# xDeepFM forward pass in raw Bass: PSUM placement of the last deep layer and the output row, and the wait on the dense input

A Trainium2 kernel in raw Bass, reviewed for correctness before it was run.

## The reference

~~~python
import numpy as np
import jax
import jax.numpy as jnp
def _softmax(x, axis=-1):
    return jax.nn.softmax(x, axis=axis)
def _gelu(x):
    return jax.nn.gelu(x, approximate=True)
def _silu(x):
    return jax.nn.silu(x)
def _sigmoid(x):
    return jax.nn.sigmoid(x)
def _layernorm(x, axis=-1, eps=1e-05):
    m = jnp.mean(x, axis=axis, keepdims=True)
    v = jnp.var(x, axis=axis, keepdims=True)
    return (x - m) / jnp.sqrt(v + eps)
def _scatter_add(tgt, idx, src, axis=0):
    return tgt.at[idx].add(src)
def _segment_sum(src, seg, n):
    return jax.ops.segment_sum(src, seg, n)
kernel_name = 'mk_rec_standalone_d1_rec_r8_047c03'
def setup_inputs(seed: int=0):
    np.random.seed(seed)
    _w = jnp.asarray
    def _rec_inputs():
        import jax
        import jax.numpy as jnp
        _rk = jax.random.key(seed)
        r_dense = -0.000171701 + 0.999137 * jax.random.normal(jax.random.fold_in(_rk, 1), (512, 13), jnp.float32)
        r_sparse = jnp.stack([jax.random.randint(jax.random.fold_in(jax.random.fold_in(_rk, 2), 0), (512,), 0, 9998, jnp.int32), jax.random.randint(jax.random.fold_in(jax.random.fold_in(_rk, 2), 1), (512,), 2, 1250, jnp.int32), jax.random.randint(jax.random.fold_in(jax.random.fold_in(_rk, 2), 2), (512,), 9, 9998, jnp.int32), jax.random.randint(jax.random.fold_in(jax.random.fold_in(_rk, 2), 3), (512,), 2, 9995, jnp.int32), jax.random.randint(jax.random.fold_in(jax.random.fold_in(_rk, 2), 4), (512,), 1, 9995, jnp.int32), jax.random.randint(jax.random.fold_in(jax.random.fold_in(_rk, 2), 5), (512,), 1, 1250, jnp.int32), jax.random.randint(jax.random.fold_in(jax.random.fold_in(_rk, 2), 6), (512,), 0, 9999, jnp.int32), jax.random.randint(jax.random.fold_in(jax.random.fold_in(_rk, 2), 7), (512,), 0, 1250, jnp.int32), jax.random.randint(jax.random.fold_in(jax.random.fold_in(_rk, 2), 8), (512,), 5, 9997, jnp.int32), jax.random.randint(jax.random.fold_in(jax.random.fold_in(_rk, 2), 9), (512,), 1, 9999, jnp.int32), jax.random.randint(jax.random.fold_in(jax.random.fold_in(_rk, 2), 10), (512,), 1, 9995, jnp.int32), jax.random.randint(jax.random.fold_in(jax.random.fold_in(_rk, 2), 11), (512,), 2, 9997, jnp.int32), jax.random.randint(jax.random.fold_in(jax.random.fold_in(_rk, 2), 12), (512,), 1, 9999, jnp.int32), jax.random.randint(jax.random.fold_in(jax.random.fold_in(_rk, 2), 13), (512,), 2, 9995, jnp.int32), jax.random.randint(jax.random.fold_in(jax.random.fold_in(_rk, 2), 14), (512,), 6, 1250, jnp.int32), jax.random.randint(jax.random.fold_in(jax.random.fold_in(_rk, 2), 15), (512,), 0, 1250, jnp.int32), jax.random.randint(jax.random.fold_in(jax.random.fold_in(_rk, 2), 16), (512,), 1, 9997, jnp.int32), jax.random.randint(jax.random.fold_in(jax.random.fold_in(_rk, 2), 17), (512,), 2, 9996, jnp.int32), jax.random.randint(jax.random.fold_in(jax.random.fold_in(_rk, 2), 18), (512,), 4, 1250, jnp.int32), jax.random.randint(jax.random.fold_in(jax.random.fold_in(_rk, 2), 19), (512,), 3, 9993, jnp.int32), jax.random.randint(jax.random.fold_in(jax.random.fold_in(_rk, 2), 20), (512,), 2, 9993, jnp.int32), jax.random.randint(jax.random.fold_in(jax.random.fold_in(_rk, 2), 21), (512,), 2, 1250, jnp.int32), jax.random.randint(jax.random.fold_in(jax.random.fold_in(_rk, 2), 22), (512,), 6, 1250, jnp.int32), jax.random.randint(jax.random.fold_in(jax.random.fold_in(_rk, 2), 23), (512,), 0, 9999, jnp.int32), jax.random.randint(jax.random.fold_in(jax.random.fold_in(_rk, 2), 24), (512,), 4, 9999, jnp.int32), jax.random.randint(jax.random.fold_in(jax.random.fold_in(_rk, 2), 25), (512,), 0, 9999, jnp.int32)], axis=1)
        return (r_dense, r_sparse)
    r_dense, r_sparse = _rec_inputs()
    def _L0_rec_setup():
        import jax, jax.numpy as jnp
        import numpy as np
        B, M, V, E, ND = (512, 26, 1250, 32, 13)
        CIN_LAYERS = (128, 128)
        DEEP = (1024, 512, 256)
        DEEP_IN = M * E + ND
        CIN_CORES = sum((h - h // 2 for h in CIN_LAYERS))
        def _xdeepfm(sparse, dense, tables, lin_sparse_w, lin_dense_w, conv1_w, conv1_b, conv2_w, conv2_b, cin_w, cin_b, W1, b1, W2, b2, W3, b3, deep_w, deep_b, bias):
            feat_idx = jnp.arange(M)
            emb = tables[feat_idx, sparse]
            linear_out = lin_sparse_w[feat_idx, sparse].sum(-1) + dense @ lin_dense_w
            x0 = emb
            xk = emb
            res = []
            for w, bb in ((conv1_w, conv1_b), (conv2_w, conv2_b)):
                h = xk.shape[1]
                hp = jnp.einsum('bhd,bmd->bhmd', xk, x0).reshape(-1, h * M, E)
                xn = jax.nn.sigmoid(jnp.einsum('oi,bid->bod', w, hp) + bb[None, :, None])
                half = xn.shape[1] // 2
                xk = xn[:, :half]
                res.append(xn[:, half:])
            cin_feat = jnp.concatenate(res, axis=1).sum(-1)
            cin_out = (cin_feat @ cin_w + cin_b)[:, 0]
            deep_x = jnp.concatenate([emb.reshape(-1, M * E), dense], axis=-1)
            h1 = jnp.tanh(deep_x @ W1 + b1)
            h2 = jnp.tanh(h1 @ W2 + b2)
            h3 = jnp.tanh(h2 @ W3 + b3)
            deep_out = (h3 @ deep_w + deep_b)[:, 0]
            return linear_out + cin_out + deep_out + bias[0]
        key = jax.random.key(seed)
        ks = jax.random.split(key, 20)
        def n(k, shp, s=0.05):
            return jax.random.normal(k, shp, dtype=jnp.float32) * s
        inp = {}
        inp['sparse'] = jax.random.randint(ks[0], (B, M), 0, V)
        inp['dense'] = jax.random.normal(ks[1], (B, ND), dtype=jnp.float32)
        inp['tables'] = n(ks[2], (M, V, E))
        inp['lin_sparse_w'] = n(ks[3], (M, V))
        inp['lin_dense_w'] = n(ks[4], (ND,))
        inp['conv1_w'] = n(ks[5], (CIN_LAYERS[0], M * M))
        inp['conv1_b'] = jnp.zeros((CIN_LAYERS[0],), jnp.float32)
        inp['conv2_w'] = n(ks[6], (CIN_LAYERS[1], CIN_LAYERS[0] // 2 * M))
        inp['conv2_b'] = jnp.zeros((CIN_LAYERS[1],), jnp.float32)
        inp['cin_w'] = n(ks[7], (CIN_CORES, 1))
        inp['cin_b'] = jnp.zeros((1,), jnp.float32)
        dims = [DEEP_IN] + list(DEEP)
        inp['W1'] = n(ks[8], (dims[0], dims[1]))
        inp['b1'] = jnp.zeros((dims[1],), jnp.float32)
        inp['W2'] = n(ks[9], (dims[1], dims[2]))
        inp['b2'] = jnp.zeros((dims[2],), jnp.float32)
        inp['W3'] = n(ks[10], (dims[2], dims[3]))
        inp['b3'] = jnp.zeros((dims[3],), jnp.float32)
        inp['deep_w'] = n(ks[11], (dims[3], 1))
        inp['deep_b'] = jnp.zeros((1,), jnp.float32)
        inp['bias'] = jnp.zeros((1,), jnp.float32)
        return inp
    _L0_rec_all = _L0_rec_setup()
    _L0_rec_in = {k: v for k, v in _L0_rec_all.items() if k in ('tables', 'lin_sparse_w', 'lin_dense_w', 'conv1_w', 'conv1_b', 'conv2_w', 'conv2_b', 'cin_w', 'cin_b', 'W1', 'b1', 'W2', 'b2', 'W3', 'b3', 'deep_w', 'deep_b', 'bias')}
    del _L0_rec_all
    return {'r_dense': r_dense, 'r_sparse': r_sparse, 'L0_rec_tables': _L0_rec_in['tables'], 'L0_rec_lin_sparse_w': _L0_rec_in['lin_sparse_w'], 'L0_rec_lin_dense_w': _L0_rec_in['lin_dense_w'], 'L0_rec_conv1_w': _L0_rec_in['conv1_w'], 'L0_rec_conv1_b': _L0_rec_in['conv1_b'], 'L0_rec_conv2_w': _L0_rec_in['conv2_w'], 'L0_rec_conv2_b': _L0_rec_in['conv2_b'], 'L0_rec_cin_w': _L0_rec_in['cin_w'], 'L0_rec_cin_b': _L0_rec_in['cin_b'], 'L0_rec_W1': _L0_rec_in['W1'], 'L0_rec_b1': _L0_rec_in['b1'], 'L0_rec_W2': _L0_rec_in['W2'], 'L0_rec_b2': _L0_rec_in['b2'], 'L0_rec_W3': _L0_rec_in['W3'], 'L0_rec_b3': _L0_rec_in['b3'], 'L0_rec_deep_w': _L0_rec_in['deep_w'], 'L0_rec_deep_b': _L0_rec_in['deep_b'], 'L0_rec_bias': _L0_rec_in['bias']}
def reference(r_dense, r_sparse, L0_rec_tables, L0_rec_lin_sparse_w, L0_rec_lin_dense_w, L0_rec_conv1_w, L0_rec_conv1_b, L0_rec_conv2_w, L0_rec_conv2_b, L0_rec_cin_w, L0_rec_cin_b, L0_rec_W1, L0_rec_b1, L0_rec_W2, L0_rec_b2, L0_rec_W3, L0_rec_b3, L0_rec_deep_w, L0_rec_deep_b, L0_rec_bias):
    import jax
    import jax.numpy as jnp
    def _L0_rec_ref(sparse, dense, tables, lin_sparse_w, lin_dense_w, conv1_w, conv1_b, conv2_w, conv2_b, cin_w, cin_b, W1, b1, W2, b2, W3, b3, deep_w, deep_b, bias):
        import jax, jax.numpy as jnp
        import numpy as np
        B, M, V, E, ND = (512, 26, 1250, 32, 13)
        CIN_LAYERS = (128, 128)
        DEEP = (1024, 512, 256)
        DEEP_IN = M * E + ND
        CIN_CORES = sum((h - h // 2 for h in CIN_LAYERS))
        def _xdeepfm(sparse, dense, tables, lin_sparse_w, lin_dense_w, conv1_w, conv1_b, conv2_w, conv2_b, cin_w, cin_b, W1, b1, W2, b2, W3, b3, deep_w, deep_b, bias):
            feat_idx = jnp.arange(M)
            emb = tables[feat_idx, sparse]
            linear_out = lin_sparse_w[feat_idx, sparse].sum(-1) + dense @ lin_dense_w
            x0 = emb
            xk = emb
            res = []
            for w, bb in ((conv1_w, conv1_b), (conv2_w, conv2_b)):
                h = xk.shape[1]
                hp = jnp.einsum('bhd,bmd->bhmd', xk, x0).reshape(-1, h * M, E)
                xn = jax.nn.sigmoid(jnp.einsum('oi,bid->bod', w, hp) + bb[None, :, None])
                half = xn.shape[1] // 2
                xk = xn[:, :half]
                res.append(xn[:, half:])
            cin_feat = jnp.concatenate(res, axis=1).sum(-1)
            cin_out = (cin_feat @ cin_w + cin_b)[:, 0]
            deep_x = jnp.concatenate([emb.reshape(-1, M * E), dense], axis=-1)
            h1 = jnp.tanh(deep_x @ W1 + b1)
            h2 = jnp.tanh(h1 @ W2 + b2)
            h3 = jnp.tanh(h2 @ W3 + b3)
            deep_out = (h3 @ deep_w + deep_b)[:, 0]
            return linear_out + cin_out + deep_out + bias[0]
        return _xdeepfm(sparse, dense, tables, lin_sparse_w, lin_dense_w, conv1_w, conv1_b, conv2_w, conv2_b, cin_w, cin_b, W1, b1, W2, b2, W3, b3, deep_w, deep_b, bias)
    y = _L0_rec_ref(r_sparse, r_dense, L0_rec_tables, L0_rec_lin_sparse_w, L0_rec_lin_dense_w, L0_rec_conv1_w, L0_rec_conv1_b, L0_rec_conv2_w, L0_rec_conv2_b, L0_rec_cin_w, L0_rec_cin_b, L0_rec_W1, L0_rec_b1, L0_rec_W2, L0_rec_b2, L0_rec_W3, L0_rec_b3, L0_rec_deep_w, L0_rec_deep_b, L0_rec_bias)
    return y
_drawn_inputs = setup_inputs
def setup_inputs(seed=0):
    import zlib
    import numpy as np
    out = dict(_drawn_inputs(seed))
    spreads = {'L0_rec_conv1_b': (0.0, 0.408),
     'L0_rec_conv2_b': (0.0, 0.344),
     'L0_rec_b1': (0.0, 0.8),
     'L0_rec_b2': (0.0, 0.8),
     'L0_rec_b3': (0.0, 0.8)}
    factors = {'r_dense': 3.456,
     'L0_rec_tables': 8.0,
     'L0_rec_lin_sparse_w': 4.15,
     'L0_rec_lin_dense_w': 4.201,
     'L0_rec_conv1_w': 8.0,
     'L0_rec_conv2_w': 8.0,
     'L0_rec_W1': 2.767,
     'L0_rec_W3': 3.716,
     'L0_rec_deep_w': 2.828}
    for name, (base, spread) in spreads.items():
        noise = np.random.default_rng([zlib.crc32(name.encode()), seed]).standard_normal(out[name].shape)
        drawn = base * np.exp(spread * noise) if base else spread * noise
        out[name] = jnp.asarray(drawn.astype(out[name].dtype))
    for name, factor in factors.items():
        out[name] = (out[name] * factor).astype(out[name].dtype)
    return out
~~~

## The kernel before

This version deadlocked:

~~~text
DeadlockException: Deadlock detected!
simulate(): machine quiescent with 54 timeline(s) still parked — deadlock:
  core 0 I-1032: parked on SemWait { wait: SyncWait { sync_type: semaphore, id: 145, ant_name: Some("xt_hi_done"), wait_mode: sem_ge_imm, wait_value: Some(1), wait_reg: None }, receive_overhead_ns: 35 }
  core 0 I-1034: parked on DeviceAcquire { device: Engine { engine: Pool, component: WAIT_STAGE }, role: OTHER, parts: DeviceParts { mask: 65535, mode: 0 } }
  core 0 I-1036: parked on DeviceAcquire { device: Engine { engine: Pool, component: WAIT_STAGE }, role: OTHER, parts: DeviceParts { mask: 65535, mode: 0 } }
  core 0 I-1038: parked on DeviceAcquire { device: Engine { engine: Pool, component: WAIT_STAGE }, role: OTHER, parts: DeviceParts { mask: 65535, mode: 0 } }
  core 0 I-1040: parked on DeviceAcquire { device: Engine { engine: Pool, component: WAIT_STAGE }, role: OTHER, parts: DeviceParts { mask: 65535, mode: 0 } }
  core 0 I-1042: parked on DeviceAcquire { device: Engine { engine: Pool, component: WAIT_STAGE }, role: OTHER, parts: DeviceParts { mask: 65535, mode: 0 } }
  core 0 I-1044: parked on DeviceAcquire { device: Engine { engine: Pool, component: WAIT_STAGE }, role: OTHER, parts: DeviceParts { mask: 65535, mode: 0 } }
  core 0 I-1047: parked on DeviceAcquire { device: Engine { engine: Pool, component: WAIT_STAGE }, role: OTHER, parts: DeviceParts { mask: 65535, mode: 0 } }
[cut]
~~~

~~~python
from contextlib import ExitStack
import concourse.bass as bass
from concourse import mybir
F32 = mybir.dt.float32
F32R = mybir.dt.float32r
I32 = mybir.dt.int32
U32 = mybir.dt.uint32
ALU = mybir.AluOpType
ACT = mybir.ActivationFunctionType
AX = mybir.AxisListType
P = 128
B, M, V, E, ND = 512, 26, 1250, 32, 13
ROW = E + 1
HALF = 64
CH = 512
CB = CH // E
PB = 2 * CB
NPAIR = B // PB
GM = P // PB
NG = M // GM
ML = M - NG * GM
GJ = NG + 1
NPR = M * (M + 1) // 2
UT = 3
UK = NPR // UT
T2 = M * HALF // P
XLO = 32
XK = XLO + M
D1, D2, D3 = 1024, 512, 256
K1, K2, K3 = 7, D1 // P, D2 // P
K1_LAST = ML * E + ND
WP = 512
DENSE_AT = 96
RX = 3
GSEM = 4
RING = 3
RP = 3
COPIED = (2, 3, 6, 7, 10, 11)
SPREAD = tuple(t for t in range(T2) if t not in COPIED)
NC, NS = len(COPIED), len(SPREAD)
RC = 6
LAY_AT = 3
DEEP_AT = 1
GROUPS = ((0, 1, 2, 3), (4, 5, 6, 7), (8, 9, 10, 11), (12,))
SPREADS_IN = (((0, 4), (0, 5)), ((0, 8), (0, 9)), ((0, 12), (1, 0)), ((1, 1),))
SUMS_IN = {0: ((1, 2),), 2: ((2, 0),), 3: ((2, 1),)}
L1_IN = {0: 0, 1: 1}
X_LOW_AT, TURN_AT, FOLD1_AT, PIECE_AT = (10, 5), 9, (5, 7), 11
WARM = 12
C_B1, C_B2, C_B3, C_DEEP, C_CB1, C_CB2, C_CIN1, C_CIN2, C_ONE, C_AUX, C_END = 0, 8, 12, 14, 16, 17, 18, 19, 20, 22, 23
SMALL_AT = 0
IND_AT = SMALL_AT + C_END
W1A_AT = IND_AT + PB
W1B_AT = W1A_AT + UT * P
FIX_AT = W1B_AT + UT * P
SEL1_AT = FIX_AT + UT * M
CONST = SEL1_AT + NPR
def build(nc, idx, table, dense_t, const, w2, mlp1, mlp2, mlp3, sel2, laid, out):
    with ExitStack() as ctx:
        top = [nc.sbuf_base]
        def space(n):
            at = (top[0] + 63) // 64 * 64
            top[0] = at + n
            assert top[0] <= nc.sbuf_usable_end, top[0]
            return at
        def sb(name, shape, dt=F32, at=None):
            n = 4
            for k in shape[1:]:
                n *= k
            return nc.alloc_sbuf_tensor_at(name, shape, dt, offset=space(n) if at is None else at)
        def ps(name, shape, dt=F32):
            return ctx.enter_context(nc.psum_tensor(name, shape, dt))
        def sem(name):
            return ctx.enter_context(nc.semaphore(name))
        const_sb = sb("const_sb", [P, CONST])
        small_sb = const_sb[:, SMALL_AT:IND_AT]
        ind_sb = const_sb[:, IND_AT:W1A_AT]
        w1a_sb = const_sb[0:UK, W1A_AT:W1B_AT].rearrange("p (u o) -> p u o", u=UT)
        w1b_sb = const_sb[0:UK, W1B_AT:FIX_AT].rearrange("p (u o) -> p u o", u=UT)
        fix_sb = const_sb[0:UK, FIX_AT:SEL1_AT].rearrange("p (u m) -> p u m", u=UT)
        sel1_f = const_sb[:, SEL1_AT:CONST].rearrange("p (u k) -> p u k", u=UT)
        aux = sb("aux", [P, B])
        lin = sb("lin", [P, NPAIR])
        lin16 = sb("lin16", [NPAIR, PB])
        row_sb = sb("row_sb", [1, B])
        fold = sb("fold", [P, 2, NPAIR, CB])
        m1_hi = sb("m1_hi", [P, K1, D1], F32R)
        m1_lo = sb("m1_lo", [P, K1, D1], F32R)
        wpiece = [sb(f"wpiece{k}", [P, WP]) for k in range(2)]
        res1 = [sb(f"res1_{k}", [P, CH]) for k in range(2)]
        res2 = [sb(f"res2_{k}", [P, CH]) for k in range(2)]
        at_a = space(2 * K1 * B * 4)
        sq = [sb(f"sq{k}", [P, UT, 2, CH], F32, at_a + k * UT * 2 * CH * 4) for k in range(2)]
        xt_hi = sb("xt_hi", [P, K1, B], F32R, at_a)
        xt_lo = sb("xt_lo", [P, K1, B], F32R, at_a + K1 * B * 4)
        at_c = space(0)
        xk = [sb(f"xk{k}", [P, 2, CH]) for k in range(2)]
        at_prod = space(0)
        prod = [sb(f"prod{k}", [P, 2, CH]) for k in range(RP)]
        copied = [sb(f"copied{k}", [P, 2, CH]) for k in range(RC)]
        raw = [sb(f"raw{k}", [P, CH]) for k in range(RX)]
        x = [sb(f"x{k}", [P, CH], F32R) for k in range(RX)]
        w1_sb = sb("w1_sb", [UK, UT, P])
        w2_sb = sb("w2_sb", [P, T2, HALF])
        sel1_sb = sb("sel1_sb", [P, UT, UK], F32R)
        sel2_sb = sb("sel2_sb", [P, T2, P], F32R)
        emb = sb("emb", [P, NPAIR, GJ, ROW])
        at_xt = space(0)
        xt = sb("xt", [P, K1, B])
        lin_row = sb("lin_row", [1, B], F32, at_xt)
        cin_row = sb("cin_row", [1, B], F32, at_xt + B * 4)
        cin2 = sb("cin2", [2, NPAIR, CB], F32, at_xt + 2 * B * 4)
        idx_sb = sb("idx_sb", [P, 2, NPAIR, GJ], I32)
        wrap = sb("wrap", [P, NPAIR, GJ])
        inside = sb("inside", [P, NPAIR, GJ])
        rows = sb("rows", [P, NPAIR, GJ], U32)
        end_c = top[0]
        sel2_f = sb("sel2_f", [P, T2, P], F32, at_prod)
        top[0] = at_c
        m2_hi = sb("m2_hi", [P, K2, D2], F32R)
        m2_lo = sb("m2_lo", [P, K2, D2], F32R)
        m3_hi = sb("m3_hi", [P, K3, D3], F32R)
        m3_lo = sb("m3_lo", [P, K3, D3], F32R)
        h1_hi = sb("h1_hi", [P, K2, B], F32R)
        h1_lo = sb("h1_lo", [P, K2, B], F32R)
        hf = [sb(f"hf{k}", [P, B]) for k in range(2)]
        h3 = sb("h3", [P, 2, B])
        top[0] = max(top[0], end_c)
        h2_hi, h2_lo = xt_hi, xt_lo
        ring = [ps(f"ring{k}", [P, 2, CH]) for k in range(RING)]
        conv = [ps(f"conv{k}", [P, CH]) for k in range(2)]
        row_ps = conv[(NPAIR - 1) % 2]
        idx_in, const_in, w2_in = sem("idx_in"), sem("const_in"), sem("w2_in")
        sel_in, dense_in = sem("sel_in"), sem("dense_in")
        piece_in = [sem("piece_in0"), sem("piece_in1")]
        piece_hi, piece_lo = sem("piece_hi"), sem("piece_lo")
        idx_step, zeroed, raw_zero = sem("idx_step"), sem("zeroed"), sem("raw_zero")
        rows_in = [sem(f"rows_in{k}") for k in range(GSEM)]
        laid_in = [sem(f"laid_in{k}") for k in range(RX)]
        raw_in = [sem(f"raw_in{k}") for k in range(RX)]
        copy_in = [sem(f"copy_in{k}") for k in range(RC)]
        sel_done = sem("sel_done")
        w1_step, fix_done = sem("w1_step"), sem("fix_done")
        x_hi_done, x_lo_done = sem("x_hi_done"), sem("x_lo_done")
        sums_done, sq_done = sem("sums_done"), sem("sq_done")
        l1_done, l1_read, xk_ready = sem("l1_done"), sem("l1_read"), sem("xk_ready")
        spread_done, prod_done, main_done = sem("spread_done"), sem("prod_done"), sem("main_done")
        l2_read, fold1_done, fold2_done = sem("l2_read"), sem("fold1_done"), sem("fold2_done")
        turned, xt_hi_done, xt_lo_done = sem("turned"), sem("xt_hi_done"), sem("xt_lo_done")
        lin_step, lin_done, lin_copied, lin_in = sem("lin_step"), sem("lin_done"), sem("lin_copied"), sem("lin_in")
        mlp_done, tanh_done = sem("mlp_done"), sem("tanh_done")
        h_hi_done, h_lo_done = sem("h_hi_done"), sem("h_lo_done")
        table_set = sem("table_set")
        aux_in, aux_done, aux_read = sem("aux_in"), sem("aux_done"), sem("aux_read")
        cin_step, cin_done, cin_copied = sem("cin_step"), sem("cin_done"), sem("cin_copied")
        cin_in, row_step = sem("cin_in"), sem("row_step")
        row_done, row_read, out_done = sem("row_done"), sem("row_read"), sem("out_done")
        NTILE = NPAIR * T2
        KW = 2 * K1
        PIECES = KW + K2 + K3 // 2
        ROWS = 16 * GJ
        LAID, RAW = 32, 32
        BH = B // 2
        cin_ps = ring[2][0:2, 0, 0:NPAIR * CB]
        MLP_BANKS = [conv[NPAIR % 2][:, :], ring[0][:, 0, :]]
        MT = [D1 // P, D2 // P, D3 // P]
        HT = sum(MT)
        def piece(k):
            if k < KW:
                n, at = P if k // 2 < K1 - 1 else K1_LAST, k % 2 * WP
                return (wpiece[k % 2][0:n, :], mlp1[k // 2 * P:k // 2 * P + n, at:at + WP],
                        m1_hi[0:n, k // 2, at:at + WP], m1_lo[0:n, k // 2, at:at + WP])
            if k < KW + K2:
                j = k - KW
                return (wpiece[k % 2][:, :], mlp2[j * P:(j + 1) * P, :], m2_hi[:, j, :], m2_lo[:, j, :])
            j = 2 * (k - KW - K2)
            return (wpiece[k % 2][:, :].rearrange("p (k n) -> p k n", k=2),
                    mlp3[j * P:(j + 2) * P, :].rearrange("(k p) n -> p k n", p=P),
                    m3_hi[:, j:j + 2, :], m3_lo[:, j:j + 2, :])
        slot_of, freed_by = {}, {}
        def sums_in(i, g):
            return [(i + ahead, u) for ahead, u in SUMS_IN.get(g, ()) if i + ahead < NPAIR]
        def spreads_in(i, g):
            return [T2 * (i + ahead) + t for ahead, t in SPREADS_IN[g] if i + ahead < NPAIR]
        def squares_up_to(i, u, c):
            return UT * c + u + 1 if i == 0 else 2 * (UT * i + u) + c + 1
        def spreads_up_to(r):
            return NS * (r // T2) + SPREAD.index(r % T2) + 1
        def copies_up_to(r):
            return NC * (r // T2) + COPIED.index(r % T2) + 1
        def tile_of_copy(n):
            return T2 * (n // NC) + COPIED[n % NC]
        def tile_of_spread(n):
            return T2 * (n // NS) + SPREAD[n % NS]
        def prod_of(r):
            if r % T2 in COPIED:
                return copied[(copies_up_to(r) - 1) % RC]
            return prod[(spreads_up_to(r) - 1) % RP]
        def enter(entry, order=[]):
            slot_of[entry] = len(order) % RING
            freed_by[entry] = order[-RING] if len(order) >= RING else None
            order.append(entry)
        for u in range(UT):
            enter(("sums", 0, u))
        enter(("spread", SPREAD[0]))
        enter(("spread", SPREAD[1]))
        for u in range(UT):
            enter(("sums", 1, u))
        for r in SPREAD[2:]:
            enter(("spread", r))
        for k in range(2):
            enter(("sums", 2, k))
            enter(("spread", T2 + SPREAD[k]))
        for i in range(1, NPAIR):
            for g in range(len(GROUPS)):
                for j, u in sums_in(i, g):
                    enter(("sums", j, u))
                for r in spreads_in(i, g):
                    enter(("spread", r))
        def l1_bank(i, c):
            return conv[1 if (i, c) == (0, 1) else i % 2]
        def sums_bank(i, u):
            return ring[slot_of["sums", i, u]]
        def spread_bank(r):
            return ring[slot_of["spread", r]]
        block = ctx.enter_context(nc.Block())
        @block.sync
        def _(sp):
            def load_piece(k):
                if k >= 2:
                    sp.wait_ge(piece_lo, k - 1)
                dst, src, _, _ = piece(k)
                sp.dma_start(dst, src).then_inc(piece_in[k % 2], 16)
            def lay_out(i):
                sp.wait_ge(rows_in[i % GSEM], ROWS * (i // GSEM + 1))
                sp.dma_start(laid[i, 0:NG * GM, :].rearrange("(j m) (b e) -> (m b) j e", m=GM, e=E),
                             emb[:, i, 0:NG, 0:E]).then_inc(laid_in[i % RX], 16)
                sp.dma_start(laid[i, NG * GM:M, :].rearrange("m (b e) -> (m b) e", e=E),
                             emb[0:ML * PB, i, NG, 0:E]).then_inc(laid_in[i % RX], 16)
            def fetch(i):
                sp.wait_ge(laid_in[i % RX], LAID * (i // RX + 1))
                if i < RX:
                    sp.wait_ge(raw_zero, i + 1)
                else:
                    sp.wait_ge(x_lo_done, 2 * (i - RX + 1))
                for c in range(2):
                    sp.dma_start(raw[i % RX][HALF * c:HALF * c + M, :], laid[i, :, c * CH:(c + 1) * CH])\
                      .then_inc(raw_in[i % RX], 16)
            def copy(n):
                r = tile_of_copy(n)
                i, t = r // T2, r % T2
                if n >= RC:
                    sp.wait_ge(main_done, tile_of_copy(n - RC) + 1)
                sp.wait_ge(laid_in[i % RX], LAID * (i // RX + 1))
                for k in range(2):
                    sp.dma_start(copied[n % RC][HALF * k:HALF * (k + 1), :, :].rearrange("p c n -> p (c n)"),
                                 laid[i, 2 * t + k, :].partition_broadcast(HALF)).then_inc(copy_in[n % RC], 16)
            sp.dma_start(idx_sb[:, :, :, :], idx).then_inc(idx_in, 16)
            sp.dma_start(const_sb[:, :], const).then_inc(const_in, 16)
            sp.dma_start(sel2_f[:, :, :], sel2).then_inc(sel_in, 16)
            sp.dma_start(w2_sb[:, :, :], w2).then_inc(w2_in, 16)
            sp.wait_ge(zeroed, 1)
            sp.dma_start(aux[DENSE_AT:DENSE_AT + ND, :], dense_t).then_inc(aux_in, 16)
            lay_out(0)
            fetch(0)
            for n in range(2):
                copy(n)
            lay_out(1)
            fetch(1)
            for n in range(2, RC):
                if n % 2 == 0:
                    sp.wait_ge(main_done, n - 1)
                copy(n)
                if n == 3:
                    lay_out(2)
            fetch(2)
            sp.dma_start(xt[ML * E:K1_LAST, K1 - 1, :], dense_t).then_inc(dense_in, 16)
            for i in range(NPAIR):
                if i < KW:
                    load_piece(i)
                for k in range(NC):
                    n = NC * i + RC + k
                    if n < NC * NPAIR:
                        copy(n)
                    if k == LAY_AT and i + RX < NPAIR:
                        lay_out(i + RX)
                if i + RX < NPAIR:
                    fetch(i + RX)
            for k in range(KW, PIECES):
                load_piece(k)
            sp.wait_ge(lin_copied, 1)
            sp.dma_start(lin_row[:, :], lin16[:, :]).then_inc(lin_in, 16)
            sp.wait_ge(cin_copied, 1)
            for c in range(2):
                sp.dma_start(cin_row[0:1, :].rearrange("p (i c b) -> p c i b", c=2, b=CB)[:, c],
                             cin2[c:c + 1, :, :]).then_inc(cin_in, 16)
            sp.wait_ge(row_read, 2)
            sp.dma_start(out.rearrange("(a b) -> a b", a=1), row_sb[:, :]).then_inc(out_done, 16)
            sp.wait_ge(out_done, 16)
        @block.gpsimd
        def _(pool):
            def gather(i):
                if i >= GSEM:
                    pool.wait_ge(rows_in[i % GSEM], ROWS * (i // GSEM))
                if i >= 2:
                    pool.wait_ge(rows_in[(i - 1) % GSEM], ROWS * ((i - 1) // GSEM + 1))
                for j in range(GJ):
                    n = P if j < NG else ML * PB
                    pool.indirect_dma_start(
                        out=emb[0:n, i, j, :], out_offset=None, in_=table,
                        in_offset=bass.IndirectOffsetOnAxis(ap=rows[0:n, i, j:j + 1], axis=0),
                    ).then_inc(rows_in[i % GSEM], 16)
            def split_piece(k):
                src, _, hi, lo = piece(k)
                pool.wait_ge(piece_in[k % 2], 16 * (k // 2 + 1))
                nc.gpsimd.tensor_copy(hi, src).then_inc(piece_hi, 1)
                pool.wait_ge(piece_hi, k + 1)
                nc.gpsimd.tensor_tensor(lo, src, hi.bitcast(F32), ALU.subtract).then_inc(piece_lo, 1)
            for k in range(RX):
                nc.gpsimd.memset(raw[k][:, :], 0.0).then_inc(raw_zero, 1)
            pool.wait_ge(idx_step, 5)
            for i in range(NPAIR):
                gather(i)
            for k in range(K1):
                n = P if k < K1 - 1 else K1_LAST
                pool.wait_ge(xt_hi_done, k + 1)
                nc.gpsimd.tensor_tensor(xt_lo[0:n, k, :], xt[0:n, k, :], xt_hi[0:n, k, :].bitcast(F32),
                                        ALU.subtract).then_inc(xt_lo_done, 1)
            pool.wait_ge(main_done, NTILE)
            pool.wait_ge(lin_done, 1)
            for k in range(KW, PIECES):
                split_piece(k)
        @block.tensor
        def _(pe):
            def slot_free(*entry):
                last = freed_by[entry]
                if last is None:
                    return
                if last[0] == "spread":
                    pe.wait_ge(prod_done, last[1] + 1)
                else:
                    pe.wait_ge(sq_done, squares_up_to(last[1], last[2], 1))
            def sums_of(i, u):
                slot_free("sums", i, u)
                for c in range(2):
                    at = HALF * c
                    if u == 0:
                        pe.wait_ge(x_lo_done, 2 * i + c + 1)
                    mm = nc.tensor.matmul(sums_bank(i, u)[0:UK, c, :], sel1_sb[at:at + XK, u, :],
                                          x[i % RX][at:at + XK, :], start=True, stop=True)
                mm.then_inc(sums_done, 1)
            def layer1(i, c):
                if i and c == 0:
                    pe.wait_ge(l1_read, 2 * i)
                if i > 1 and c == 0:
                    pe.wait_ge(l2_read, i - 1)
                if i and c:
                    pe.wait_ge(l1_read, 2 * i + 1)
                if (i, c) == (0, 1):
                    pe.wait_ge(aux_read, 1)
                for u in range(UT):
                    pe.wait_ge(sq_done, squares_up_to(i, u, c))
                    for q in range(2):
                        o = slice(q * HALF, (q + 1) * HALF)
                        mm = nc.tensor.matmul(l1_bank(i, c)[o, :], w1_sb[:, u, o], sq[i % 2][0:UK, u, c, :],
                                              start=(u == 0), stop=(u == UT - 1))
                mm.then_inc(l1_done, 1)
            def spread_tile(r):
                i, t = r // T2, r % T2
                if t == SPREAD[0]:
                    pe.wait_ge(x_lo_done, 2 * (i + 1))
                slot_free("spread", r)
                for c in range(2):
                    at = HALF * c
                    mm = nc.tensor.matmul(spread_bank(r)[:, c, :], sel2_sb[at:at + XK, t, :],
                                          x[i % RX][at:at + XK, :], start=True, stop=True)
                mm.then_inc(spread_done, 1)
            def main(r):
                i, t = r // T2, r % T2
                if t == 0:
                    pe.wait_ge(l1_read, 2 * (i + 1))
                pe.wait_ge(prod_done, r + 1)
                for c in range(2):
                    mm = nc.tensor.matmul(conv[i % 2][c * HALF:(c + 1) * HALF, :], w2_sb[:, t, :], prod_of(r)[:, c, :],
                                          start=(t == 0), stop=(t == T2 - 1))
                mm.then_inc(main_done, 1)
            deep_layers = ((m1_hi, m1_lo, K1, xt_hi, xt_lo), (m2_hi, m2_lo, K2, h1_hi, h1_lo),
                           (m3_hi, m3_lo, K3, h2_hi, h2_lo))
            def deep(layer, mt):
                hi, lo, kt, xh, xl = deep_layers[layer]
                start = sum(MT[:layer])
                n = start + mt
                if n >= 2:
                    pe.wait_ge(tanh_done, n - 1)
                for k in range(kt):
                    if n == 0:
                        pe.wait_ge(xt_lo_done, k + 1)
                    if layer and mt == 0:
                        pe.wait_ge(h_lo_done, start - kt + k + 1)
                    r = K1_LAST if layer == 0 and k == K1 - 1 else P
                    for j, (w, h) in enumerate(((hi, xh), (lo, xh), (hi, xl))):
                        mm = nc.tensor.matmul(MLP_BANKS[n % 2], w[0:r, k, mt * P:(mt + 1) * P],
                                              h[0:r, k, :], start=(k == 0 and j == 0),
                                              stop=(k == kt - 1 and j == 2))
                mm.then_inc(mlp_done, 1)
            def deep_halves(layer, mt):
                hi, lo, kt, xh, xl = deep_layers[layer]
                n = sum(MT[:layer]) + mt
                pe.wait_ge(tanh_done, n - 1)
                for h in range(2):
                    at = slice(h * BH, (h + 1) * BH)
                    for k in range(kt):
                        for j, (w, x_) in enumerate(((hi, xh), (lo, xh), (hi, xl))):
                            mm = nc.tensor.matmul(MLP_BANKS[n % 2][:, at], w[:, k, mt * P:(mt + 1) * P],
                                                  x_[:, k, at], start=(k == 0 and j == 0),
                                                  stop=(k == kt - 1 and j == 2))
                    mm.then_inc(mlp_done, 1)
            pe.wait_ge(const_in, 16)
            pe.wait_ge(w1_step, 2)
            for u in range(UT):
                mm = nc.tensor.matmul(conv[0][0:M, 0:P], fix_sb[:, u, :], w1a_sb[:, u, :],
                                      start=(u == 0), stop=(u == UT - 1))
            mm.then_inc(fix_done, 1)
            pe.wait_ge(sel_in, 16)
            for k in range(WARM):
                nc.tensor.matmul(conv[1][:, :], sel2_f[:, 0, :], sel2_f[:, 0:4, :].rearrange("p t o -> p (t o)"),
                                 start=True, stop=True)
            pe.wait_ge(aux_in, 16)
            nc.tensor.matmul(conv[1][0:1, :], small_sb[:, C_AUX:C_AUX + 1], aux[:, :], start=True, stop=True)\
              .then_inc(aux_done, 1)
            pe.wait_ge(sel_done, 1)
            for u in range(UT):
                sums_of(0, u)
            pe.wait_ge(w1_step, 4)
            layer1(0, 0)
            pe.wait_ge(sel_done, 2)
            spread_tile(SPREAD[0])
            spread_tile(SPREAD[1])
            layer1(0, 1)
            pe.wait_ge(w2_in, 16)
            for u in range(UT):
                sums_of(1, u)
                main(u)
            spread_tile(SPREAD[2])
            main(3)
            spread_tile(SPREAD[3])
            layer1(1, 0)
            for r in SPREAD[4:-1]:
                spread_tile(r)
            for t in range(4, 8):
                main(t)
            spread_tile(SPREAD[-1])
            layer1(1, 1)
            for t in range(8, T2 - 1):
                main(t)
            for k in range(2):
                sums_of(2, k)
                spread_tile(T2 + SPREAD[k])
            main(T2 - 1)
            for i in range(1, NPAIR):
                for g, tiles_now in enumerate(GROUPS):
                    for j, u in sums_in(i, g):
                        sums_of(j, u)
                    for r in spreads_in(i, g):
                        spread_tile(r)
                    for t in tiles_now:
                        main(T2 * i + t)
                    if i == NPAIR - 1 and g == DEEP_AT:
                        pe.wait_ge(piece_lo, KW)
                        pe.wait_ge(l2_read, NPAIR - 1)
                        deep(0, 0)
                    if g in L1_IN and i + 1 < NPAIR:
                        layer1(i + 1, L1_IN[g])
            pe.wait_ge(lin_step, 1)
            nc.tensor.matmul(ring[1][0:NPAIR, 1, 0:PB], lin[:, :], ind_sb[:, :], start=True, stop=False)
            nc.tensor.matmul(ring[1][0:NPAIR, 1, 0:PB], emb[0:ML * PB, :, NG, E], ind_sb[0:ML * PB, :],
                             start=False, stop=True).then_inc(lin_done, 1)
            for layer in range(3):
                pe.wait_ge(piece_lo, (KW, KW + K2, PIECES)[layer])
                for mt in range(1 if layer == 0 else 0, MT[layer] - (1 if layer == 2 else 0)):
                    deep(layer, mt)
                if layer == 0:
                    pe.wait_ge(cin_step, 2)
                    nc.tensor.matmul(cin_ps, small_sb[:, C_ONE:C_ONE + 2], fold[:, 0, :, :], start=True, stop=True)\
                      .then_inc(cin_done, 1)
            deep_halves(2, MT[2] - 1)
            pe.wait_ge(l2_read, NPAIR)
            pe.wait_ge(tanh_done, HT - 1)
            nc.tensor.matmul(row_ps[0:1, :], small_sb[:, C_DEEP:C_DEEP + 1], h3[:, 0, :], start=True, stop=False)
            for h in range(2):
                pe.wait_ge(tanh_done, HT + h)
                nc.tensor.matmul(row_ps[0:1, h * BH:(h + 1) * BH], small_sb[:, C_DEEP + 1:C_DEEP + 2],
                                 h3[:, 1, h * BH:(h + 1) * BH], start=False, stop=True).then_inc(row_done, 1)
        @block.scalar
        def _(act):
            def x_high(i):
                act.wait_ge(raw_in[i % RX], RAW * (i // RX + 1))
                if i < RX:
                    act.wait_ge(zeroed, 2 + i)
                else:
                    act.wait_ge(spread_done, NS * (i - RX + 1))
                nc.scalar.activation(x[i % RX][0:DENSE_AT, :], raw[i % RX][0:DENSE_AT, :], ACT.Copy)\
                  .then_inc(x_hi_done, 1)
            def squares(i, u):
                act.wait_ge(sums_done, UT * i + u + 1)
                if i >= 2 and u == 0:
                    act.wait_ge(l1_done, 2 * (i - 1))
                for c in range(2):
                    nc.scalar.activation(sq[i % 2][0:UK, u, c, :], sums_bank(i, u)[0:UK, c, :], ACT.Square)\
                      .then_inc(sq_done, 1)
            def sigmoid(i, c, between=None):
                bank = l1_bank(i, c)
                act.wait_ge(l1_done, 2 * i + c + 1)
                if c == 0 and i >= 2:
                    act.wait_ge(prod_done, T2 * (i - 1))
                    act.wait_ge(fold1_done, i - 1)
                for q in range(2):
                    nc.scalar.activation(xk[i % 2][q * HALF:(q + 1) * HALF, c, :], bank[0:HALF, :], ACT.Sigmoid,
                                         bias=small_sb[0:HALF, C_CB1:C_CB1 + 1]).then_inc(xk_ready, 1)
                if between is not None:
                    x_high(between)
                nc.scalar.activation(res1[i % 2][c * HALF:(c + 1) * HALF, :], bank[HALF:P, :], ACT.Sigmoid,
                                     bias=small_sb[HALF:P, C_CB1:C_CB1 + 1]).then_inc(l1_read, 1)
            def sigmoid2(i):
                act.wait_ge(main_done, T2 * (i + 1))
                if i >= 2:
                    act.wait_ge(fold2_done, i - 1)
                nc.scalar.activation(res2[i % 2][:, :], conv[i % 2][:, :], ACT.Sigmoid,
                                     bias=small_sb[:, C_CB2:C_CB2 + 1]).then_inc(l2_read, 1)
            def piece_high(k):
                src, _, hi, _ = piece(k)
                act.wait_ge(piece_in[k % 2], 16 * (k // 2 + 1))
                nc.scalar.activation(hi, src, ACT.Copy).then_inc(piece_hi, 1)
            act.wait_ge(zeroed, 1)
            nc.scalar.activation(row_sb[0:1, 0:1], aux[0:1, 0:1], ACT.Sigmoid).then_inc(table_set, 1)
            act.wait_ge(const_in, 16)
            nc.scalar.activation(sel1_sb[:, :, :], sel1_f[:, :, :], ACT.Copy).then_inc(sel_done, 1)
            act.wait_ge(sel_in, 16)
            nc.scalar.activation(sel2_sb[:, :, :], sel2_f[:, :, :], ACT.Copy).then_inc(sel_done, 1)
            x_high(0)
            act.wait_ge(table_set, 1)
            act.wait_ge(aux_done, 1)
            nc.scalar.activation(row_sb[:, :], conv[1][0:1, :], ACT.Copy).then_inc(aux_read, 1)
            for c in range(2):
                for u in range(UT):
                    act.wait_ge(sums_done, u + 1)
                    nc.scalar.activation(sq[0][0:UK, u, c, :], sums_bank(0, u)[0:UK, c, :], ACT.Square).then_inc(sq_done, 1)
            act.wait_ge(sel_done, 2)
            sigmoid(0, 0)
            sigmoid(0, 1, 1)
            for u in range(UT):
                squares(1, u)
            sigmoid(1, 0)
            x_high(2)
            sigmoid(1, 1)
            squares(2, 0)
            squares(2, 1)
            for i in range(1, NPAIR):
                sigmoid2(i - 1)
                if i + 1 < NPAIR:
                    squares(i + 1, 2)
                if i + 2 < NPAIR:
                    x_high(i + 2)
                if i <= KW:
                    piece_high(i - 1)
                if i + 1 < NPAIR:
                    sigmoid(i + 1, 0)
                    sigmoid(i + 1, 1)
                if i + 2 < NPAIR:
                    squares(i + 2, 0)
                    squares(i + 2, 1)
            act.wait_ge(l1_done, 2 * NPAIR)
            act.wait_ge(turned, 2 * NPAIR)
            act.wait_ge(dense_in, 32)
            for k in range(K1):
                n = P if k < K1 - 1 else K1_LAST
                nc.scalar.activation(xt_hi[0:n, k, :], xt[0:n, k, :], ACT.Copy).then_inc(xt_hi_done, 1)
            sigmoid2(NPAIR - 1)
            act.wait_ge(lin_done, 1)
            nc.scalar.activation(lin16[:, :], ring[1][0:NPAIR, 1, 0:PB], ACT.Copy).then_inc(lin_copied, 1)
            n = 0
            for layer, bias in enumerate((C_B1, C_B2, C_B3)):
                for mt in range(MT[layer] - (1 if layer == 2 else 0)):
                    act.wait_ge(mlp_done, n + 1)
                    if layer < 2 and n >= 2:
                        act.wait_ge(h_lo_done, n - 1)
                    dst = hf[n % 2][:, :] if layer < 2 else h3[:, mt, :]
                    nc.scalar.activation(dst, MLP_BANKS[n % 2], ACT.Tanh,
                                         bias=small_sb[:, bias + mt:bias + mt + 1]).then_inc(tanh_done, 1)
                    n += 1
                if layer == 0:
                    act.wait_ge(cin_done, 1)
                    nc.scalar.activation(cin2[:, :, :], cin_ps.rearrange("p (i b) -> p i b", b=CB),
                                         ACT.Copy).then_inc(cin_copied, 1)
            for h in range(2):
                at = slice(h * BH, (h + 1) * BH)
                act.wait_ge(mlp_done, HT + h)
                nc.scalar.activation(h3[:, 1, at], MLP_BANKS[(HT - 1) % 2][:, at], ACT.Tanh,
                                     bias=small_sb[:, C_B3 + 1:C_B3 + 2]).then_inc(tanh_done, 1)
        @block.vector
        def _(dve):
            def x_low(i):
                dve.wait_ge(x_hi_done, i + 1)
                for c in range(2):
                    at = HALF * c
                    nc.vector.tensor_tensor(x[i % RX][at + XLO:at + XK, :], raw[i % RX][at:at + M, :],
                                            x[i % RX][at:at + M, :].bitcast(F32), ALU.subtract).then_inc(x_lo_done, 1)
            def fold1_of(i):
                dve.wait_ge(l1_read, 2 * (i + 1))
                nc.vector.tensor_reduce(fold[:, 0, i, :], res1[i % 2][:, :].rearrange("p (b d) -> p b d", d=E),
                                        AX.X, ALU.add).then_inc(fold1_done, 1)
            def fold2_of(i):
                dve.wait_ge(l2_read, i + 1)
                nc.vector.tensor_reduce(fold[:, 1, i, :], res2[i % 2][:, :].rearrange("p (b d) -> p b d", d=E),
                                        AX.X, ALU.add).then_inc(fold2_done, 1)
            def piece_low(k):
                src, _, hi, lo = piece(k)
                dve.wait_ge(piece_hi, k + 1)
                nc.vector.tensor_tensor(lo, src, hi.bitcast(F32), ALU.subtract).then_inc(piece_lo, 1)
            def turn(i):
                dve.wait_ge(rows_in[i % GSEM], ROWS * (i // GSEM + 1))
                at = i * PB
                nc.vector.transpose(xt[:, 0:NG, at:at + PB], emb[:, i, 0:NG, 0:E]).then_inc(turned, 1)
                nc.vector.transpose(xt[0:ML * E, K1 - 1, at:at + PB], emb[0:ML * PB, i, NG, 0:E]).then_inc(turned, 1)
            dve.wait_ge(idx_in, 16)
            nc.vector.tensor_scalar(wrap[:, :, :], idx_sb[:, 0, :, :], 0.0, float(V), ALU.is_lt, ALU.mult)\
              .then_inc(idx_step, 1)
            dve.wait_ge(idx_step, 1)
            nc.vector.tensor_tensor(inside[:, :, :], idx_sb[:, 0, :, :], wrap[:, :, :], ALU.add).then_inc(idx_step, 1)
            dve.wait_ge(idx_step, 2)
            nc.vector.tensor_scalar(wrap[:, :, :], inside[:, :, :], 0.0, float(V - 1), ALU.max, ALU.min)\
              .then_inc(idx_step, 1)
            dve.wait_ge(idx_step, 3)
            nc.vector.tensor_tensor(rows[:, :, :], wrap[:, :, :], idx_sb[:, 1, :, :], ALU.add).then_inc(idx_step, 2)
            nc.vector.memset(aux[:, :], 1.0).then_inc(zeroed, 1)
            for k in range(RX):
                nc.vector.memset(x[k][:, :].bitcast(F32), 0.0).then_inc(zeroed, 1)
            dve.wait_ge(const_in, 16)
            nc.vector.tensor_tensor(w1b_sb[:, :, :], w1a_sb[:, :, :], w1b_sb[:, :, :], ALU.add).then_inc(w1_step, 1)
            dve.wait_ge(w1_step, 1)
            nc.vector.tensor_scalar(w1a_sb[:, :, :], w1b_sb[:, :, :], 0.5, None, ALU.mult).then_inc(w1_step, 1)
            dve.wait_ge(fix_done, 1)
            nc.vector.tensor_copy(w1a_sb[0:M, 0, :], conv[0][0:M, 0:P]).then_inc(w1_step, 1)
            dve.wait_ge(w1_step, 3)
            nc.vector.tensor_copy(w1_sb[:, :, :], w1a_sb[:, :, :]).then_inc(w1_step, 1)
            x_low(0)
            for i in range(NPAIR):
                for t in range(T2):
                    r = i * T2 + t
                    n = copies_up_to(r) - 1 if t in COPIED else spreads_up_to(r) - 1
                    if t == 0:
                        dve.wait_ge(xk_ready, 4 * (i + 1))
                    if t in COPIED:
                        dve.wait_ge(copy_in[n % RC], 32 * (n // RC + 1))
                        left = copied[n % RC]
                    else:
                        dve.wait_ge(spread_done, n + 1)
                        if n >= RP:
                            dve.wait_ge(main_done, tile_of_spread(n - RP) + 1)
                        left = spread_bank(r)
                    nc.vector.tensor_tensor(prod_of(r)[:, :, :].rearrange("p c n -> p (c n)"),
                                            left[:, :, :].rearrange("p c n -> p (c n)"),
                                            xk[i % 2][:, :, :].rearrange("p c n -> p (c n)"),
                                            ALU.mult).then_inc(prod_done, 1)
                    k = min(i, 1)
                    if i == 0 and t == 1:
                        x_low(1)
                    if t == X_LOW_AT[k] and i + 2 < NPAIR:
                        x_low(i + 2)
                    if t == FOLD1_AT[k]:
                        fold1_of(i)
                    if t == (0 if i == NPAIR - 1 else TURN_AT):
                        turn(i)
                    if t == TURN_AT and i:
                        fold2_of(i - 1)
                    if t == PIECE_AT and 1 <= i <= KW:
                        piece_low(i - 1)
            nc.vector.tensor_reduce(lin[:, :], emb[:, :, 0:NG, E], AX.X, ALU.add).then_inc(lin_step, 1)
            fold2_of(NPAIR - 1)
            dve.wait_ge(fold1_done, NPAIR)
            nc.vector.tensor_scalar(fold[:, 0, :, :], fold[:, 0, :, :], small_sb[:, C_CIN1:C_CIN1 + 1], None,
                                    ALU.mult).then_inc(cin_step, 1)
            dve.wait_ge(cin_step, 1)
            dve.wait_ge(fold2_done, NPAIR)
            nc.vector.scalar_tensor_tensor(fold[:, 0, :, :], fold[:, 1, :, :], small_sb[:, C_CIN2:C_CIN2 + 1],
                                           fold[:, 0, :, :], ALU.mult, ALU.add).then_inc(cin_step, 1)
            dve.wait_ge(lin_step, 1)
            dve.wait_ge(lin_done, 1)
            n = 0
            for layer, (hi, lo) in enumerate(((h1_hi, h1_lo), (h2_hi, h2_lo))):
                for mt in range(MT[layer]):
                    dve.wait_ge(tanh_done, n + 1)
                    if layer and mt == 0:
                        dve.wait_ge(mlp_done, MT[0])
                    nc.vector.tensor_copy(hi[:, mt, :], hf[n % 2][:, :]).then_inc(h_hi_done, 1)
                    dve.wait_ge(h_hi_done, n + 1)
                    nc.vector.tensor_tensor(lo[:, mt, :], hf[n % 2][:, :], hi[:, mt, :].bitcast(F32),
                                            ALU.subtract).then_inc(h_lo_done, 1)
                    n += 1
            dve.wait_ge(aux_read, 1)
            dve.wait_ge(lin_in, 16)
            nc.vector.tensor_tensor(lin_row[:, :], lin_row[:, :], row_sb[:, :], ALU.add).then_inc(row_step, 1)
            dve.wait_ge(row_step, 1)
            dve.wait_ge(cin_in, 32)
            nc.vector.tensor_tensor(lin_row[:, :], lin_row[:, :], cin_row[:, :], ALU.add).then_inc(row_step, 1)
            dve.wait_ge(row_step, 2)
            for h in range(2):
                at = slice(h * BH, (h + 1) * BH)
                dve.wait_ge(row_done, h + 1)
                nc.vector.tensor_tensor(row_sb[:, at], row_ps[0:1, at], lin_row[:, at], ALU.add).then_inc(row_read, 1)
def kernel(r_dense, r_sparse, L0_rec_tables, L0_rec_lin_sparse_w, L0_rec_lin_dense_w, L0_rec_conv1_w,
           L0_rec_conv1_b, L0_rec_conv2_w, L0_rec_conv2_b, L0_rec_cin_w, L0_rec_cin_b, L0_rec_W1, L0_rec_b1,
           L0_rec_W2, L0_rec_b2, L0_rec_W3, L0_rec_b3, L0_rec_deep_w, L0_rec_deep_b, L0_rec_bias):
    import numpy as np
    import concourse.bacc as bacc
    from concourse.bass_utils import run_bass_kernel_spmd
    a = np.asarray
    f32 = np.float32
    first = np.array([m for m in range(M)] + [m for m in range(M) for n in range(m + 1, M)])
    second = np.array([m for m in range(M)] + [n for m in range(M) for n in range(m + 1, M)])
    tiles = lambda w: np.ascontiguousarray(w.reshape(UT, UK, -1).transpose(1, 0, 2))
    conv1 = a(L0_rec_conv1_w).reshape(P, M, M)
    conv2 = a(L0_rec_conv2_w)[HALF:].reshape(HALF, HALF, T2, 2)
    pair_of = np.arange(NPR)
    sel1 = np.zeros((P, NPR), f32)
    sel2 = np.zeros((P, T2, 2, HALF), f32)
    for at in (0, XLO, HALF, HALF + XLO):
        sel1[at + first, pair_of] = 1
        sel1[at + second, pair_of] = 1
        for m in range(M):
            sel2[at + m, m // 2, m % 2, :] = 1
    fix = np.zeros((NPR, M), f32)
    fix[pair_of, first] = -1
    fix[pair_of, second] = -1
    fix[np.arange(M), np.arange(M)] = 1
    p = np.arange(P)
    feature = np.zeros((P, GJ), np.int32)
    for j in range(GJ):
        n = P if j < NG else ML * PB
        feature[:n, j] = j * GM + p[:n] // PB
    batch = np.broadcast_to(p[:, None] % PB, feature.shape)
    at = np.arange(NPAIR)[None, :, None] * PB + batch[:, None, :]
    idx = a(r_sparse)[at, np.broadcast_to(feature[:, None, :], at.shape)]
    ind = np.zeros((P, PB), f32)
    ind[p, p % PB] = 1
    small = np.zeros((P, C_END), f32)
    small[:, C_B1:C_B2] = a(L0_rec_b1).reshape(-1, P).T
    small[:, C_B2:C_B3] = a(L0_rec_b2).reshape(-1, P).T
    small[:, C_B3:C_DEEP] = a(L0_rec_b3).reshape(-1, P).T
    small[:, C_DEEP:C_CB1] = a(L0_rec_deep_w).reshape(-1, P).T
    small[:, C_CB1] = a(L0_rec_conv1_b)
    for j in range(2):
        small[j * HALF:(j + 1) * HALF, C_CB2] = a(L0_rec_conv2_b)[HALF:]
        small[j * HALF:(j + 1) * HALF, C_CIN1] = a(L0_rec_cin_w)[:HALF, 0]
        small[j * HALF:(j + 1) * HALF, C_CIN2] = a(L0_rec_cin_w)[HALF:, 0]
        small[j * HALF:(j + 1) * HALF, C_ONE + j] = 1
    small[0, C_AUX], small[1, C_AUX], small[2, C_AUX] = a(L0_rec_cin_b)[0], a(L0_rec_deep_b)[0], a(L0_rec_bias)[0]
    small[DENSE_AT:DENSE_AT + ND, C_AUX] = a(L0_rec_lin_dense_w)
    mlp1 = np.zeros((K1 * P, D1), f32)
    mlp1[:M * E + ND] = a(L0_rec_W1)
    base = np.broadcast_to(feature[:, None, :] * V, idx.shape)
    rowwise = lambda w: tiles(w).reshape(UK, -1)
    const = np.zeros((P, CONST), f32)
    const[:, SMALL_AT:IND_AT] = small
    const[:, IND_AT:W1A_AT] = ind
    const[:UK, W1A_AT:W1B_AT] = rowwise(conv1[:, first, second].T)
    const[:UK, W1B_AT:FIX_AT] = rowwise(conv1[:, second, first].T)
    const[:UK, FIX_AT:SEL1_AT] = rowwise(fix)
    const[:, SEL1_AT:CONST] = sel1
    arrays = {
        "idx": np.ascontiguousarray(np.stack([idx, base], axis=1).astype(np.int32)),
        "table": np.concatenate([a(L0_rec_tables), a(L0_rec_lin_sparse_w)[:, :, None]], axis=2).reshape(M * V, ROW),
        "dense_t": np.ascontiguousarray(a(r_dense).T),
        "const": const,
        "w2": np.ascontiguousarray(conv2.transpose(3, 1, 2, 0).reshape(P, T2, HALF)),
        "mlp1": mlp1, "mlp2": a(L0_rec_W2), "mlp3": a(L0_rec_W3),
        "sel2": np.ascontiguousarray(sel2.reshape(P, T2, P)),
    }
    nc = bacc.Bacc("TRN2", target_bir_lowering=False, num_devices=1)
    args = {k: nc.dram_tensor(f"in_{k}", v.shape, mybir.dt.from_np(v.dtype), kind="ExternalInput").ap()
            for k, v in arrays.items()}
    laid = nc.dram_tensor("laid", (NPAIR, M, 2 * CH), F32, kind="Internal").ap()
    out = nc.dram_tensor("out_row", (B,), F32, kind="ExternalOutput").ap()
    build(nc, laid=laid, out=out, **args)
    r = run_bass_kernel_spmd(nc, [{f"in_{k}": v for k, v in arrays.items()}], core_ids=[0])
    return r.results[0]["out_row"]
~~~

## The change

The kernel computes an xDeepFM forward pass (embedding gather, two CIN layers, a three-layer tanh MLP and a linear term) for a batch of 512, with hand-placed semaphores on five engines. This revision gives each half of the last MLP tile and each half of the output row its own PSUM bank. TensorE can then write the second half while ScalarE or VectorE reads the first. The wait before the split of `xt` is also matched to the single DMA that loads the dense features.

~~~diff
--- before.py
+++ after.py
@@ -159,13 +159,15 @@
         KW = 2 * K1
         PIECES = KW + K2 + K3 // 2
         ROWS = 16 * GJ
         LAID, RAW = 32, 32
-        BH = B // 2
-        cin_ps = ring[2][0:2, 0, 0:NPAIR * CB]
         MLP_BANKS = [conv[NPAIR % 2][:, :], ring[0][:, 0, :]]
         MT = [D1 // P, D2 // P, D3 // P]
         HT = sum(MT)
+        BH = B // 2
+        cin_ps = ring[2][0:2, 0, 0:NPAIR * CB]
+        half_bank = [MLP_BANKS[(HT - 1) % 2][:, 0:BH], ring[1][:, 0, 0:BH]]
+        row_half = [row_ps[0:1, 0:BH], ring[2][0:1, 1, 0:BH]]
         def piece(k):
             if k < KW:
                 n, at = P if k // 2 < K1 - 1 else K1_LAST, k % 2 * WP
                 return (wpiece[k % 2][0:n, :], mlp1[k // 2 * P:k // 2 * P + n, at:at + WP],
@@ -410,9 +412,9 @@
                 for h in range(2):
                     at = slice(h * BH, (h + 1) * BH)
                     for k in range(kt):
                         for j, (w, x_) in enumerate(((hi, xh), (lo, xh), (hi, xl))):
-                            mm = nc.tensor.matmul(MLP_BANKS[n % 2][:, at], w[:, k, mt * P:(mt + 1) * P],
+                            mm = nc.tensor.matmul(half_bank[h], w[:, k, mt * P:(mt + 1) * P],
                                                   x_[:, k, at], start=(k == 0 and j == 0),
                                                   stop=(k == kt - 1 and j == 2))
                     mm.then_inc(mlp_done, 1)
             pe.wait_ge(const_in, 16)
@@ -485,12 +487,14 @@
                       .then_inc(cin_done, 1)
             deep_halves(2, MT[2] - 1)
             pe.wait_ge(l2_read, NPAIR)
             pe.wait_ge(tanh_done, HT - 1)
-            nc.tensor.matmul(row_ps[0:1, :], small_sb[:, C_DEEP:C_DEEP + 1], h3[:, 0, :], start=True, stop=False)
+            for h in range(2):
+                nc.tensor.matmul(row_half[h], small_sb[:, C_DEEP:C_DEEP + 1], h3[:, 0, h * BH:(h + 1) * BH],
+                                 start=True, stop=False)
             for h in range(2):
                 pe.wait_ge(tanh_done, HT + h)
-                nc.tensor.matmul(row_ps[0:1, h * BH:(h + 1) * BH], small_sb[:, C_DEEP + 1:C_DEEP + 2],
+                nc.tensor.matmul(row_half[h], small_sb[:, C_DEEP + 1:C_DEEP + 2],
                                  h3[:, 1, h * BH:(h + 1) * BH], start=False, stop=True).then_inc(row_done, 1)
         @block.scalar
         def _(act):
             def x_high(i):
@@ -570,9 +574,9 @@
                     squares(i + 2, 0)
                     squares(i + 2, 1)
             act.wait_ge(l1_done, 2 * NPAIR)
             act.wait_ge(turned, 2 * NPAIR)
-            act.wait_ge(dense_in, 32)
+            act.wait_ge(dense_in, 16)
             for k in range(K1):
                 n = P if k < K1 - 1 else K1_LAST
                 nc.scalar.activation(xt_hi[0:n, k, :], xt[0:n, k, :], ACT.Copy).then_inc(xt_hi_done, 1)
             sigmoid2(NPAIR - 1)
@@ -594,9 +598,9 @@
                                          ACT.Copy).then_inc(cin_copied, 1)
             for h in range(2):
                 at = slice(h * BH, (h + 1) * BH)
                 act.wait_ge(mlp_done, HT + h)
-                nc.scalar.activation(h3[:, 1, at], MLP_BANKS[(HT - 1) % 2][:, at], ACT.Tanh,
+                nc.scalar.activation(h3[:, 1, at], half_bank[h], ACT.Tanh,
                                      bias=small_sb[:, C_B3 + 1:C_B3 + 2]).then_inc(tanh_done, 1)
         @block.vector
         def _(dve):
             def x_low(i):
@@ -706,9 +710,9 @@
             dve.wait_ge(row_step, 2)
             for h in range(2):
                 at = slice(h * BH, (h + 1) * BH)
                 dve.wait_ge(row_done, h + 1)
-                nc.vector.tensor_tensor(row_sb[:, at], row_ps[0:1, at], lin_row[:, at], ALU.add).then_inc(row_read, 1)
+                nc.vector.tensor_tensor(row_sb[:, at], row_half[h], lin_row[:, at], ALU.add).then_inc(row_read, 1)
 def kernel(r_dense, r_sparse, L0_rec_tables, L0_rec_lin_sparse_w, L0_rec_lin_dense_w, L0_rec_conv1_w,
            L0_rec_conv1_b, L0_rec_conv2_w, L0_rec_conv2_b, L0_rec_cin_w, L0_rec_cin_b, L0_rec_W1, L0_rec_b1,
            L0_rec_W2, L0_rec_b2, L0_rec_W3, L0_rec_b3, L0_rec_deep_w, L0_rec_deep_b, L0_rec_bias):
     import numpy as np
~~~

## The check

The check is the build for the chip, then a run in the instruction-level simulator with its race detector on. The run must end, and the outputs must be finite and agree with the reference within bounds. The ways it can end:

A. it passes
B. a data race: two accesses to the same memory (SBUF, PSUM or DRAM) that nothing orders, a PSUM bank conflict among them
C. a semaphore race: a wait that different increments can meet, or an increment or clear that is not ordered with a wait and can change what the wait sees
D. deadlock or hang: instructions wait on each other for ever, whether the build finds the cycle, the simulator stops, or the run times out
E. NaN or inf turns up in an output or on the way
F. wrong values: finite, but they differ from the reference by more than the check allows
G. a read of memory that was never written or still holds another tile's data, or an access out of bounds
H. the build refuses the kernel: no space, an operand or instruction that the hardware rules do not allow, or a check of the builder such as low-precision accumulation
I. the chip stops the program with an error

## The review, before the run

Constants: NPAIR=16, T2=13, NTILE=208, HT=14, BH=256, KW=14, PIECES=24.

**Earlier stop.** `dense_in` has one producer, the SP load of `xt[ML*E:K1_LAST, K1 - 1, :]`, worth 16. ScalarE now waits for 16. Pool's parked wait on `xt_hi_done` depended on that wait.
- The other conditions are met before it: `l1_done` reaches 32 during i=14, and `turned` reaches 32 at t=0 of i=15.
- `deep(0, 0)` at i=15, g=1 waits for `xt_lo_done`, `piece_lo` 14 and `l2_read` 15. None of these needs a later PE instruction.

**New PSUM placement.** `ring` holds six banks and `conv` two.
- Tile n=13 selects `MLP_BANKS[1]`, so `half_bank` is `ring[0]` bank 0 and `ring[1]` bank 0. `row_half` is `conv[1]` and `ring[2]` bank 1.
- `lin` uses `ring[1]` bank 1 and `cin_ps` uses `ring[2]` bank 0, so neither shares a bank with the new halves.
- All ring reads for spreads are finished, because `main(207)` waited for `prod_done` 208. The square reads are finished through `sq_done` in `layer1`.
- `ring[0]` bank 0 was last read by tanh 11, and `deep_halves` waits `tanh_done` ≥ 12.
- `conv[1]` was last read by `sigmoid2(15)`, covered by `pe.wait_ge(l2_read, NPAIR)`.
- ScalarE reading half 0 while PE writes half 1 now touches two banks. The same holds for VectorE on the row.
- Both row groups are open at once. The Trainium skill's PSUM page says a starting matmul clears the written bits over its whole bank and quadrant. Separate banks keep the two groups apart.

**Counts at the tail.**
- `mlp_done`: 13 from `deep`, then 14 and 15. ScalarE waits `HT + h` = 14, 15.
- `tanh_done`: 13, then 14, 15. PE waits 13, 14, 15.
- `row_done` 1, 2 and `row_read` 2 match. `cin_in` is 32 from two DMAs and `lin_in` is 16 from one.

**SBUF overlays**, as byte offsets from `at_c`:
- `m2`/`m3` (0–40960) cover `xk`, `prod` and `copied[0..4]`. Pool waits `main_done` 208.
- `h1_hi`/`h1_lo` (40960–73728) cover `copied[5]`, `raw`, `x`, the weights and the start of `emb`. VectorE waits `lin_done`, which follows every `main` and the last `emb` read.
- `hf` and `h3` (73728–81920) lie inside `emb` (70272–85056, ROW=33). ScalarE waits `lin_done` first, so the early `deep(0, 0)` cannot release tanh too soon.
- `lin_row`, `cin_row` and `cin2` reuse `xt` at 85056, beyond `h3`. Pool's reads of `xt` reach PE by `xt_lo_done`, then `lin_done`, `lin_copied` and SP.
- `xt_hi`/`xt_lo` over `sq` follow `l1_done` 32. `h2` over `xt_hi` follows `mlp_done` 8.
- `sel2_f` over `prod`: the first product needs a spread, which needs `sel_done` 2 and comes after the warm matmuls on PE.

**Shared semaphores.** `piece_hi` and `piece_lo` pass from ScalarE/VectorE to Pool at k=14. Pool's wait on `main_done` 208 follows `piece_low(13)` at i=14, so the increments cannot mix. The `rows_in`, `laid_in`, `raw_in` and `copy_in` rounds are each fully awaited before reuse.

**Tail deadlock.**
- SP loads pieces 16–23 on Pool's `piece_lo`. Pool waits for `main_done`, `lin_done` and the loads of pieces 14–23.
- ScalarE waits for `cin_done` after layer 0. Its `cin_step` comes before VectorE's split loop.
- No cycle was found.

**Uninitialised reads.** `emb[64:128, :, 6]` and `xt[77:128, 6]` are never read. The last K tile uses 77 rows.

**Shapes and numerics.** Each half is 256 columns, and every out, in and rhs pair agrees. The three-product hi/lo split is unchanged. Allocation is unchanged and built before.

**Least trusted place.** The code after the `dense_in` wait never ran in the previous version, so its overlays rest on reading alone. The handoffs `lin_done` → `hf` and `lin_copied` → `lin_row` matter most, and both close.

Chances: A 0.87, B 0.04, C 0.02, D 0.02, E 0.005, F 0.025, G 0.01, H 0.005, I 0.005.

Forecast: A

## The result

The version passed the check. It also gave the right result on a Trainium2 chip.

## Why

**The wait that stopped the earlier version.** In code order on SP, the only load that raises `dense_in` is `sp.dma_start(xt[ML * E:K1_LAST, K1 - 1, :], dense_t).then_inc(dense_in, 16)`. Later on ScalarE's list stood `act.wait_ge(dense_in, 32)`, followed by the activations that raise `xt_hi_done`. Pool's wait on `xt_hi_done` was the parked one that the printed report shows.

The count could only reach 16, so 32 was never met. This was a short count and not a cycle. The report as printed does not show ScalarE's own parked wait, so that link rests on the code. The change to 16 and the passing run agree with it.

**Why the first early MLP tile does not block.** PE issues `deep(0, 0)` inside the last pair, after the group with g=1. It needs `xt_lo_done`, hence `turned` at 32. VectorE gives the last `turn` at t=0 of i=15, and that product's spread was issued in i=14, g=2. No later PE instruction is needed. `pe.wait_ge(l2_read, NPAIR - 1)` also frees `conv[0]`, which `sigmoid2(14)` reads and `MLP_BANKS[0]` reuses.

**The halves of the last MLP tile.** `half_bank` puts half 0 in bank 0 of `ring[0]` and half 1 in bank 0 of `ring[1]`.
- Bank 0 of `ring[0]` was last read by tanh n=11, and `pe.wait_ge(tanh_done, n - 1)` with n=13 waits for 12.
- Bank 0 of `ring[1]` was last read as a spread or a sum. `main(207)` waited for `prod_done` 208, and `layer1` waited for the squares.
- The linear row uses the other bank of `ring[1]`.

ScalarE may therefore read half 0 while PE writes half 1. Leaving both halves in one bank would let `act.wait_ge(mlp_done, HT + h)` release a read of that bank while PE was still writing it. That is the collision that the Trainium skill's "PSUM — Partial Sum Buffer" describes. The old layout with the corrected wait was not run.

**The halves of the output row.** Both groups are now opened with `start=True` before either is finished. They sit in `conv[1]` and in bank 1 of `ring[2]`. Had both stayed in `row_ps`, the second start would have cleared the first group's written bits. Half 0's `start=False` matmul would then have overwritten the contribution of `h3[:, 0, :]` and not added to it. That variant was not run.

`pe.wait_ge(l2_read, NPAIR)` protects `conv[1]` from the last `sigmoid2`. `cin_ps` is in bank 0 of `ring[2]`.

**Counts.** `mlp_done` runs 13, 14, 15 and `tanh_done` 13, 14, 15, against waits of `HT + h` and `HT - 1`. `row_done` and `row_read` both end at 2.

**SBUF overlays after the old stopping point.** `hf` and `h3` lie inside `emb`. `act.wait_ge(lin_done, 1)` comes before the first tanh, and `lin_done` is raised by the matmul that reads `emb` last. Without that wait, the early `deep(0, 0)` could have released a tanh over `emb` before the linear term was summed. The DMA into `lin_row` follows `lin_copied`, so the reads of `xt` are over.

**Not settled.** The pass covers the count and the bank layout together. No run separates them, so the runs do not show that the new banks were necessary.

## On a chip

This version also gave the right result on a Trainium2 chip, but the runs do not cover other timings: the PSUM skill page already named says that colliding accesses raise an error when the streams overlap, and that colliding reads mostly get wrong data. That the accesses cannot meet rests on the separate banks and waits in the code.

## The review in hindsight

The forecast was right. Two steps decided it: matching `dense_in` to its one producer worth 16, and assigning each half to a physical bank, with the result that "Separate banks keep the two groups apart." The byte offsets of the overlays also hold when recomputed, for example `emb` at 70272–85056 and `h3` ending at 81920.

One small gap remains. The review listed `l2_read` 15 only as a condition that `deep(0, 0)` must meet to avoid blocking. It did not say that the same wait frees `conv[0]`, which that tile overwrites while the last pair is still in progress. The line was in the code and it holds, so the forecast was not affected.

## What to carry to other kernels

When a wait is corrected in a version that stopped there, review everything behind it as new code, since none of it ran in that version. When an output is split so that one engine can read the first part while TensorE writes the second, give each part its own PSUM bank, and name the last reader of each bank and the wait that covers it. When the split also opens two accumulation groups at once, check that they do not share a bank and quadrant, because a starting matmul clears the written bits over all of it.
